# A change to a kernel

A Trainium2 kernel in raw Bass. Each change is traced through the code before it is run; then its result is given, and at the end why.

## The inputs

From the reference program:

~~~python
kernel_name = 'mk_seq_preln_d2_jaxref_r8_32ae03'
~~~

The reference program's inputs, by name, type and shape:

~~~text
L0_attn_x: float32 [8, 256, 256]
L0_attn_W: float32 [256, 256]
L0_attn_g1: float32 [16]
L0_attn_g2: float32 [16]
L0_attn_g3: float32 [16]
L0_ffn_gate_w: float32 [4, 256]
L0_ffn_w1: float32 [4, 512, 256]
L0_ffn_w3: float32 [4, 512, 256]
L0_ffn_w2: float32 [4, 256, 512]
L0_ffn_sw1: float32 [256, 256]
L0_ffn_sw3: float32 [256, 256]
L0_ffn_sw2: float32 [256, 256]
L1_attn_Wk: float32 [256, 256]
L1_attn_Wv: float32 [256, 256]
L1_attn_Wr: float32 [256, 256]
L1_attn_Wo: float32 [256, 256]
L1_attn_tm_k: float32 [1, 1, 256]
L1_attn_tm_v: float32 [1, 1, 256]
L1_attn_tm_r: float32 [1, 1, 256]
L1_attn_time_decay: float32 [256]
L1_attn_time_first: float32 [256]
L1_attn_ln_g: float32 [256]
L1_attn_ln_b: float32 [256]
L1_ffn_gate_w: float32 [8, 256]
L1_ffn_gate_b: float32 [8]
L1_ffn_w1: float32 [8, 512, 256]
L1_ffn_b1: float32 [8, 512]
L1_ffn_w2: float32 [8, 256, 256]
L1_ffn_b2: float32 [8, 256]
~~~

## The kernel

This version passes the check below. Parts that the changes do not touch are left out, as marked.

~~~python
from contextlib import ExitStack, contextmanager
import numpy as np
import concourse.bass as bass
from concourse import mybir
ALU = mybir.AluOpType
ACT = mybir.ActivationFunctionType
F32 = mybir.dt.float32
F32R = mybir.dt.float32r
AX_X = mybir.AxisListType.X
P = 128
B, T, D = 8, 256, 256
TOK = B * T
NT = TOK // P
KB = D // P
S = T // P
# ... lines 16 to 19 left out
def f32(ap):
    return ap.bitcast(F32)
def at_least(eng, semaphore, value):
    if not (isinstance(value, int) and value <= 0):
        eng.wait_ge(semaphore, value)
def upto(value, most):
    return min(value, most) if isinstance(value, int) else value
def split_product(pe, out, lhs, rhs, k_blocks):
    steps = [(a, c, k) for k in range(k_blocks) for a, c in ((0, 0), (0, 1), (1, 0))]
    for n, (a, c, k) in enumerate(steps):
        last = pe.matmul(out, lhs(a, k), rhs(c, k), start=(n == 0), stop=(n == len(steps) - 1))
# ... lines 31 to 33 left out
def shared_memory(nc, ctx):
    m = Names()
    sb = lambda name, shape, dt=F32: ctx.enter_context(nc.sbuf_tensor(name, shape, dt))
    m.x_res = sb("x_res", [P, NT, D])
    m.ident = sb("ident", [P, P])
# ... lines 39 to 51 left out
    m.banks = ctx.enter_context(nc.psum_tensor("banks", [P, 8, 512], F32))
    return m
def attention_phase(nc, m, A, ctx, k, first_inputs):
# ... lines 55 to 59 left out
    sb = lambda name, shape, dt=F32: ctx.enter_context(nc.sbuf_tensor(f"a_{name}", shape, dt))
    sem = lambda name: nc.alloc_semaphore(f"a_{name}")
# ... lines 62 to 84 left out
    (x_rest, wt_here, g_here, w_here, id_zero, id_ready, half_ready, upper_ready, iota_done,
# ... lines 86 to 88 left out
     eps_done, rstd_done, row_done, mean_done, w_ready) = (
        sem(n) for n in
# ... lines 91 to 94 left out
        "eps_done rstd_done row_done mean_done w_ready".split())
    cols_here, sq_first = sem("cols_here"), sem("sq_first")
    x_first = [sem(f"x{b}_here") for b in range(2)]
    first_here = sem("first_here")
    early_normed, early_in, early_turned, early_stored = (
        sem(n) for n in "early_normed early_in early_turned early_stored".split())
    own, early = m.banks[:, 0, :], m.banks[:, 1, :]
    busy = m.banks[:, 7, 0:T]
    squares = lambda b: own if b == 0 else early
    av = lambda n: m.banks[:, 2 + n % 2, 0:T]
    yraw = lambda n: m.banks[:, 2 + n % 2, T:2 * T]
    scores = m.banks[:, 4:8, :].rearrange("p i (s t) -> p i s t", s=S)
# ... lines 107 to 118 left out
    def schedule(w):
# ... lines 120 to 149 left out
        for b in range(B):
            for p in range(NQ):
# ... lines 152 to 162 left out
                if n > 0:
                    w.take_out(n - 1)
                    w.rows(n - 1)
# ... lines 166 to 200 left out
        last = NQ * B - 1
        w.take_out(last)
        w.early_turn(0)
        w.rows(last)
# ... lines 205 to 224 left out
    class Work:
# ... lines 226 to 251 left out
        def rows(self, n): pass
# ... lines 253 to 261 left out
    block = ctx.enter_context(nc.Block())
    @block.sync
    def _(sp):
# ... lines 265 to 282 left out
        for hb, part in enumerate(w2_lo):
            sp.dma_start(f32(part[:]), e_first("w2T", hb)).then_inc(first_here, 16)
# ... lines 285 to 291 left out
    def _(pe):
        class PE(Work):
            def turn_x(self, b):
# ... lines 295 to 297 left out
                for k in range(KB):
                    for s in range(S):
                        last = pe.transpose(early[:, (k * S + s) * P:(k * S + s + 1) * P],
                                            xn[:, s, k * P:(k + 1) * P], m.ident[:])
# ... lines 302 to 326 left out
            def spread(self, b, half):
# ... lines 328 to 330 left out
                for k in range(KB) if half is None else (half,):
                    for s in range(S):
                        at = s * NH + k * NH // KB
                        last = pe.transpose(own[:, k * T + s * P:k * T + (s + 1) * P],
                                            rr_wide[:, at:at + NH // KB, :].rearrange("p h d -> p (h d)"), m.ident[:])
                last.then_inc(rr_in, 1)
            def turn_u(self, b):
                pe.wait_ge(u_ready, whole(b))
                for s in range(S):
                    for k in range(KB):
                        last = pe.transpose(own[:, s * D + k * P:s * D + (k + 1) * P],
                                            ut[:, b % 2, k, s * P:(s + 1) * P], m.ident[:])
                last.then_inc(v_in, 1)
            def score(self, n):
# ... lines 345 to 352 left out
                for s in range(S):
                    for i in range(QH):
                        rows = slice(32 * i, 32 * i + 32)
                        last = pe.matmul(scores[:, i, s, :], qt[rows, b % 2, e, k, s * P:(s + 1) * P],
                                         ut[rows, b % 2, k, :], start=True, stop=True)
                last.then_inc(s_ready, 1)
            def turn_e(self, n):
                if self.maxima:
                    pe.wait_ge(exp_done, 2 * n + 2)
                    for i in range(QH):
                        for s in range(S):
                            for r in range(S):
                                last = pe.transpose(scores[:, i, r, s * P:(s + 1) * P],
                                                    ebuf[:, n % 3, S * i + s, r * P:(r + 1) * P], m.ident[:])
# ... lines 367 to 383 left out
            def rows(self, n):
                pe.wait_ge(outt_ready, n + 1)
                for s in range(S):
                    last = pe.transpose(yraw(n)[:, s * P:(s + 1) * P], outt[:, n % 2, s * P:(s + 1) * P], m.ident[:])
                last.then_inc(yraw_in, 1)
            def turn_y(self, b):
                pe.wait_ge(ytok_done, NQ * b + NQ)
                pe.wait_ge(v_ready, min(b + 3, B))
                for k in range(KB):
                    for s in range(S):
                        last = pe.transpose(own[:, (k * S + s) * P:(k * S + s + 1) * P],
                                            ytok[:, b % 2, s, k * P:(k + 1) * P], m.ident[:])
# ... lines 396 to 405 left out
            def early_turn(self, c):
# ... lines 407 to 409 left out
                for kb in range(KB):
                    for s in range(S):
                        last = pe.transpose(m.banks[:, 4 + c, (kb * S + s) * P:(kb * S + s + 1) * P],
                                            k.xn[:, S * c + s, kb * P:(kb + 1) * P], m.ident[:])
# ... lines 414 to 427 left out
    def _(act):
        class Act(Work):
            def copy_x(self, b):
                act.wait_ge(xt_in, b + 1)
                at_least(act, wt_in, b)
                act.activation(xt[:].rearrange("p k t -> p (k t)"), early, ACT.Copy).then_inc(xt_ready, 1)
            def copy_w(self, b):
# ... lines 435 to 440 left out
                act.activation(wt_x[:, b % 2].rearrange("p k t -> p (k t)"), early, ACT.Copy).then_inc(wt_ready, 1)
            def make_q(self, b, half):
# ... lines 443 to 447 left out
                for e in range(2):
                    last = act.activation(qt[:, b % 2, e, half, :], ut[:, b % 2, half, :], ACT.Copy,
# ... lines 450 to 473 left out
            def turn_e(self, n):
                if self.maxima:
                    act.wait_ge(turned_in, n + 1)
                    at_least(act, av_done, n)
                    act.activation(turned[:], scores.rearrange("p i s t -> p (i s) t"), ACT.Copy).then_inc(turned_ready, 1)
            def take_out(self, n):
                act.wait_ge(av_done, n + 1)
                at_least(act, yraw_in, n - 1)
                act.activation(outt[:, n % 2, :], av(n), ACT.Copy).then_inc(outt_ready, 1)
            def copy_y(self, b):
                act.wait_ge(yt_in, b + 1)
                at_least(act, proj_in, b)
                act.activation(yt[:].rearrange("p k t -> p (k t)"), own, ACT.Copy).then_inc(yt_ready, 1)
            def early_turn(self, c):
                act.wait_ge(early_in, c + 1)
                act.activation(k.xt[:, c].rearrange("p k t -> p (k t)"), m.banks[:, 4 + c, :], ACT.Copy).then_inc(early_turned, 1)
# ... lines 490 to 493 left out
    def _(dve):
        class Dve(Work):
            def __init__(self, maxima):
                self.maxima = maxima
                self.counted, self.steps = 1, 4
# ... lines 499 to 547 left out
            def then(self, ins):
                self.steps += 1
                ins.then_inc(prep, 1)
                dve.wait_ge(prep, self.steps)
# ... lines 552 to 621 left out
        class Start(Dve):
            def __init__(self):
                self.maxima = None
                self.counted = self.steps = 0
# ... lines 626 to 635 left out
        start.then(dve.scalar_tensor_tensor(out=gq[:], in0=g1[:], scalar=float(DH) ** -0.5, in1=g2[:],
                                            op0=ALU.mult, op1=ALU.mult))
        start.then(dve.scalar_tensor_tensor(out=abs_gq[:], in0=gq[:], scalar=-1.0, in1=gq[:], op0=ALU.mult, op1=ALU.max))
# ... lines 639 to 643 left out
    def _(pool):
        class Pool(Work):
# ... lines 646 to 666 left out
            def root(self, b):
                pool.wait_ge(ms_ready, b + 1)
                for half in halves(b):
                    part = lambda tile: tile if half is None else tile.rearrange("p (s k h) -> p k s h", s=S, k=KB)[:, half]
                    pool.tensor_tensor(part(rr[:]), part(ms_eps[:]), part(m.neg_half[:, 0:S * NH]), ALU.pow).then_inc(rr_found, 1)
# ... lines 672 to 696 left out
        pool.memset(m.ident[:], 0.0).then_inc(id_zero, 1)
        pool.memset(m.neg_half[:], -0.5).then_inc(half_ready, 1)
        pool.wait_ge(id_zero, 1)
        pool.affine_select(out=m.ident[:], in_=m.ident[:], compare_op=ALU.not_equal, fill=1.0, base=0,
# ... lines 701 to 703 left out
        pool.affine_select(out=m.upper[:], in_=m.ones[:], compare_op=ALU.is_ge, fill=0.0, base=-1,
                           pattern=[[1, P]], channel_multiplier=-1).then_inc(upper_ready, 1)
        pool.iota(ints["count_up"][:], [[1, P]], base=0, channel_multiplier=0).then_inc(iota_done, 1)
        pool.iota(ints["group_starts"][:], [[P, NT]], base=0, channel_multiplier=0).then_inc(iota_done, 1)
        pool.iota(ints["token"][:], [[0, 2], [P, NT]], base=-TOK, channel_multiplier=1).then_inc(iota_done, 1)
        pool.iota(ints["neg_row"][:], [[0, 1]], base=0, channel_multiplier=-1).then_inc(iota_done, 1)
        pool.iota(ints["f0"][:], [[1, 4]], base=-4, channel_multiplier=0).then_inc(iota_done, 1)
        pool.iota(ints["f1"][:], [[1, 8]], base=-8, channel_multiplier=0).then_inc(iota_done, 1)
        pool.iota(row_i[:], [[0, 1]], base=0, channel_multiplier=1).then_inc(row_done, 1)
        pool.memset(sixteenth[:], 1.0 / DH).then_inc(row_done, 1)
        pool.wait_ge(row_done, 2)
        pool.affine_select(out=sixteenth[:], in_=sixteenth[:], compare_op=ALU.is_ge, fill=0.0, base=0,
                           pattern=[[-DH, 8]], channel_multiplier=1).then_inc(mean_done, 1)
        pool.wait_ge(mean_done, 1)
        pool.affine_select(out=mean_of[:], in_=sixteenth[:], compare_op=ALU.is_ge, fill=0.0, base=DH - 1,
# ... lines 719 to 724 left out
def gate_products(pe, m, k, b):
    for s in range(S):
        at = (S * b + s) * k.experts
        for kb in range(KB):
            last = pe.matmul(m.banks[:, 1, at:at + k.experts], k.turned(b)[:, kb, s * P:(s + 1) * P], k.gate[:, kb, :],
# ... lines 730 to 739 left out
def mixture_memory(nc, v, ctx, side):
    k = Names()
    sb = lambda name, shape, dt=F32: ctx.enter_context(nc.sbuf_tensor(f"{v.tag}_{name}", shape, dt, side=side))
# ... lines 743 to 746 left out
    k.slot_of = sb("slot_of", [P, v.tiles], mybir.dt.uint32)
# ... lines 748 to 751 left out
    k.xn_dram = nc.dram_tensor(f"{v.tag}_xn", [TOK + 1, D], F32).ap()
    k.y_dram = nc.dram_tensor(f"{v.tag}_y", [2 * TOK + v.tiles * P, D], F32).ap()
    return k
def weight_part(nc, v, part, ctx, side):
    sb = lambda name, shape: ctx.enter_context(nc.sbuf_tensor(f"{v.tag}_{name}", shape, F32R, side=side))
    return ([sb(f"w13_{part}{kb}", [P, v.experts, 2 * v.hidden]) for kb in range(KB)],
            [sb(f"w2_{part}{hb}", [P, v.experts, D]) for hb in range(v.hb)])
def weight_units(v, k):
    AT_ONCE = 1024
    parts = []
    for his, los in zip(*k.weights):
        for hi, lo in zip(his, los):
            step = AT_ONCE // hi.shape[2]
            for e in range(0, v.experts, step):
                parts.append((hi[:, e:e + step, :], lo[:, e:e + step, :]))
    k.up_parts, k.all_parts = KB * v.experts * 2 * v.hidden // AT_ONCE, len(parts)
    def take_low(dve, n):
        hi, lo = parts[n]
        dve.wait_ge(k.hi_done, n + 1)
        dve.tensor_tensor(lo, f32(lo), f32(hi), ALU.subtract).then_inc(k.lo_done, 1)
    k.take_low = take_low
    return parts, take_low
class Ranking:
    def __init__(self, nc, m, v, k, ctx):
        E, NTL = v.experts, v.tiles
        I32, F16 = mybir.dt.int32, mybir.dt.float16
        sb = lambda name, shape, dt=F32: ctx.enter_context(nc.sbuf_tensor(f"{v.tag}k_{name}", shape, dt))
        sem = lambda name: nc.alloc_semaphore(f"{v.tag}k_{name}")
        self.m, self.v, self.k = m, v, k
        self.mx, self.oh, self.eq, self.imin = sb("mx", [P, 2, NT]), sb("oh", [P, 2, E, NT]), sb("eq", [P, E, NT]), sb("imin", [P, NT])
        self.lg2, self.both, self.ex = (sb(n, [P, E, NT]) for n in ("lg2", "both", "ex"))
        self.diff, self.ex2, self.total = (sb(n, [P, NT]) for n in ("diff", "ex2", "total"))
        self.count_of, self.before, self.upto_here, self.full, self.rank, self.picked = (
            sb(n, [P, E, NT]) for n in ("count", "before", "upto_here", "full", "rank", "picked"))
        self.zeros = sb("zeros", [P, E * NT])
        self.ne, self.group_end, self.base, self.groups_of = (sb(n, [P, E]) for n in ("ne", "group_end", "base", "groups_of"))
        self.posf, self.pos_i = sb("posf", [P, 2, NT]), sb("pos_i", [P, 2, NT], I32)
        self.tile_i, self.row_i = sb("tile_i", [P, 2 * NT], I32), sb("row_i", [P, 2 * NT], I32)
        self.tile_f, self.row_f, self.token = (sb(n, [P, 2 * NT], F16) for n in ("tile_f", "row_f", "token"))
        self.numbers, self.row_oh = sb("numbers", [P, P, 2 * NT], F16), sb("row_oh", [P, P, 2 * NT], F16)
        self.tile_oh, self.tile_tok = sb("tile_oh", [P, NTL, 2 * NT], F16), sb("tile_tok", [P, NTL, 2 * NT], F16)
        self.tile_plane = sb("tile_plane", [P, NTL, NT], F16)
# ... lines 794 to 802 stand in the diff
        pool.memset(self.zeros[:], 0.0).then_inc(self.zeros_ready, 1)
    def lay_out(self, act):
        act.activation(self.token[:], self.m.token[:], ACT.Copy).then_inc(self.numbered, 1)
        act.activation(self.numbers[:], self.m.count_up[:].unsqueeze(2).broadcast_to([P, P, 2 * NT]),
                       ACT.Copy).then_inc(self.numbered, 1)
    def exponentials(self, act):
        act.wait_ge(self.picks, 1)
        act.activation(self.ex[:], self.eq[:], ACT.Exp).then_inc(self.exponentials_done, 1)
        act.activation(self.ex2[:], self.diff[:], ACT.Exp).then_inc(self.exponentials_done, 1)
    def negate(self, act):
        act.wait_ge(self.tiles_known, 1)
        act.activation(self.tile_plane[:], self.tile_oh[:, :, 0:NT], ACT.Copy, scale=-1.0).then_inc(self.first_plane, 1)
    def count(self, pe):
        flat = self.both[:].rearrange("p e t -> p (e t)")
        pe.wait_ge(self.ranked, 1)
        pe.matmul(self.upto_psum, self.m.upper[:], flat, start=True, stop=True)
        pe.matmul(self.count_psum, self.m.ones[:], flat, start=True, stop=True).then_inc(self.counted, 1)
    def list(self, pe):
# ... lines 821 to 825 left out
        pe.wait_ge(self.first_plane, 1)
# ... lines 827 to 829 left out
        last.then_inc(self.planed, 1)
    def Steps(self, dve):
        return RankSteps(self, dve)
class RankSteps:
    def __init__(self, rank, dve):
        self.k, self.m, self.v, self.t, self.dve, self.done = rank.k, rank.m, rank.v, rank, dve, 0
# ... lines 836 to 839 left out
        self.flat = lambda t: t[:].rearrange("p e t -> p (e t)")
    def then(self, ins):
        self.done += 1
        ins.then_inc(self.t.step, 1)
        self.dve.wait_ge(self.t.step, self.done)
    def choose(self, c):
        t, dve, then, over_e = self.t, self.dve, self.then, self.over_e
# ... lines 847 to 852 left out
        if c == 0:
            then(dve.scalar_tensor_tensor(out=self.flat(t.lg2), in0=t.oh[:, 0].rearrange("p e t -> p (e t)"), scalar=-3e38,
                                          in1=self.flat(self.k.logits), op0=ALU.mult, op1=ALU.add))
# ... lines 856 to 860 left out
    def place(self):
        t, dve, then, over_e, over_t, flat = self.t, self.dve, self.then, self.over_e, self.over_t, self.flat
        dve.wait_ge(t.counted, 1)
        dve.wait_ge(t.zeros_ready, 1)
        then(dve.tensor_copy(flat(t.count_of), t.count_psum))
        then(dve.tensor_tensor_scan(flat(t.upto_here), flat(t.count_of), t.zeros[:], 0.0, ALU.add, ALU.add))
# ... lines 867 to 871 left out
        then(dve.tensor_tensor(t.base[:], t.group_end[:], t.groups_of[:], ALU.subtract))
        then(dve.scalar_tensor_tensor(out=t.base[:], in0=t.base[:], scalar=float(P), in1=t.before[:, :, 0],
                                      op0=ALU.mult, op1=ALU.subtract))
    def positions(self):
        t, dve, then, flat = self.t, self.dve, self.then, self.flat
        then(dve.tensor_tensor(flat(t.rank), t.upto_psum, flat(t.before), ALU.add))
        then(dve.tensor_tensor(t.rank[:], t.rank[:], self.over_t(t.base[:]), ALU.add))
# ... lines 879 to 886 left out
        then(dve.tensor_copy(t.row_f[:], t.row_i[:]))
    def tables(self):
        t, dve, NTL = self.t, self.dve, self.v.tiles
        wide = lambda ap, n: ap[:].unsqueeze(1).broadcast_to([P, n, 2 * NT])
        dve.wait_ge(t.numbered, 2)
        dve.tensor_tensor(t.tile_oh[:], wide(t.tile_f, NTL), t.numbers[:, 0:NTL, :], ALU.is_equal).then_inc(t.tiles_known, 1)
        dve.tensor_tensor(t.row_oh[:], wide(t.row_f, P), t.numbers[:], ALU.is_equal)
        dve.wait_ge(t.tiles_known, 1)
        dve.tensor_tensor(t.tile_tok[:], t.tile_oh[:], wide(t.token, NTL), ALU.mult).then_inc(t.rows_ready, 1)
    def experts(self):
        t, dve, then, E, NTL = self.t, self.dve, self.then, self.v.experts, self.v.tiles
        dve.tensor_scalar(t.neg_spare[:], self.m.count_up[:, 0:NTL], -float(P), self.m.neg_row[:, 0:1], ALU.mult, ALU.add)
        then(dve.tensor_tensor(t.passed[:], t.group_end[:].unsqueeze(1).broadcast_to([P, NTL, E]),
                               self.m.count_up[:, 0:NTL].unsqueeze(2).broadcast_to([P, NTL, E]), ALU.is_le))
        then(dve.tensor_reduce(t.ef[:], t.passed[:], AX_X, ALU.add))
# ... lines 902 to 919 stand in the diff
        if self.v.gated == "all":
            then(dve.tensor_reduce(t.total[:], self.e_last(t.ex[:]), AX_X, ALU.add))
        else:
            then(dve.tensor_scalar(t.total[:], t.ex2[:], 1.0, None, ALU.add))
        then(dve.reciprocal(weight[:, 0, :], t.total[:]))
        then(dve.tensor_tensor(weight[:, 1, :], t.ex2[:], weight[:, 0, :], ALU.mult))
def shared_up(pe, k, banks, turned):
    HS = k.shared_hidden
    for j, bank in enumerate(banks):
        for hb in range(HS // P):
            col = j * HS + hb * P
            for kb in range(KB):
                last = pe.matmul(bank[:, hb * S * P:(hb + 1) * S * P], k.s13[:, kb, col:col + P], turned[:, kb, :],
                                 start=(kb == 0), stop=(kb == KB - 1))
    return last
# ... lines 935 to 938 left out
            last = pe.matmul(result[:, s * D:(s + 1) * D], h[:, hb * S * P + s * P:hb * S * P + (s + 1) * P],
                             k.s2[:, hb, :], start=(hb == 0), stop=(hb == HSB - 1))
    return last
def first_front(nc, m, v, k, ctx, block):
    E, HS = v.experts, k.shared_hidden
    HSB = HS // P
    sb = lambda name, shape, dt=F32: ctx.enter_context(nc.sbuf_tensor(f"{v.tag}r_{name}", shape, dt))
    sem = lambda name: nc.alloc_semaphore(f"{v.tag}r_{name}")
    th, s1, h = (sb(n, [P, 2, HSB * S * P]) for n in ("th", "s1", "h"))
    xn, spare = k.xn, sb("spare", [1, D])
    FRONT = B - LATE
    (xn_ready, xt_in, xt_ready, logits_in, logits_ready, spare_zero, up_done, th_done, s1_done, h_done, down_done, added) = (
        sem(n) for n in "xn_ready xt_in xt_ready logits_in logits_ready spare_zero up_done th_done s1_done h_done "
        "down_done added".split())
    k.stored, k.hi_done, k.lo_done = (sem(n) for n in "stored hi_done lo_done".split())
# ... lines 954 to 959 stand in the diff
    result = m.banks[:, 7, :]
    @block.sync
    def _(sp):
        sp.wait_ge(spare_zero, 1)
        sp.dma_start(k.xn_dram[TOK:TOK + 1], spare[:]).then_inc(k.stored, 16)
        for b in range(EARLY, B):
            sp.wait_ge(xn_ready, b - EARLY + 1)
            sp.dma_start(k.xn_dram[S * P * b:S * P * (b + 1)].rearrange("(s p) d -> p s d", p=P),
                         xn[:, S * b:S * b + S, :]).then_inc(k.stored, 16)
    @block.gpsimd
    def _(pool):
        pool.memset(spare[:], 0.0).then_inc(spare_zero, 1)
        rank.clear(pool)
    @block.tensor
    def _(pe):
        def turn(b):
            pe.wait_ge(xn_ready, b - EARLY + 1)
            at_least(pe, xt_ready, b - EARLY - 1)
            for kb in range(KB):
                for s in range(S):
                    last = pe.transpose(m.banks[:, 2 * (b % 2), (kb * S + s) * P:(kb * S + s + 1) * P],
                                        xn[:, S * b + s, kb * P:(kb + 1) * P], m.ident[:])
# ... lines 982 to 1015 left out
    def _(act):
        def take_x(b):
            act.wait_ge(xt_in, b - EARLY + 1)
            act.activation(k.turned(b).rearrange("p k t -> p (k t)"), m.banks[:, 2 * (b % 2), :], ACT.Copy).then_inc(xt_ready, 1)
        def take_high(n):
            hi, lo = parts[n]
            act.activation(hi, f32(lo), ACT.Copy).then_inc(k.hi_done, 1)
# ... lines 1023 to 1027 left out
        for n in range(3):
            take_high(n)
# ... lines 1030 to 1032 left out
        take_high(3)
        take_high(4)
        tanh(1)
        take_high(5)
        take_high(6)
        take_x(6)
        take_high(7)
        take_x(7)
        take_high(8)
        take_high(9)
# ... lines 1043 to 1046 left out
        take_high(10)
        take_high(11)
# ... lines 1049 to 1053 left out
    def _(dve):
# ... lines 1055 to 1073 left out
        take_low(dve, 0)
        take_low(dve, 1)
        gated(0)
        for n in range(2, 5):
            take_low(dve, n)
        gated(1)
        add(0)
        for n in range(5, 10):
            take_low(dve, n)
        gated(2)
        dve.wait_ge(logits_in, B - EARLY)
        dve.tensor_copy(k.logits[:], m.banks[:, 1, 0:NT * E].rearrange("p (t e) -> p e t", e=E)).then_inc(logits_ready, 1)
        dve.wait_ge(logits_ready, 1)
        steps = rank.Steps(dve)
        steps.choose(0)
        steps.choose(1)
        steps.pair()
        add(1)
        gated(3)
        add(2)
        steps.place()
        steps.positions()
        gated(4)
        add(3)
# ... lines 1098 to 1104 stand in the diff
        steps.weigh()
        add(5)
def second_front(nc, m, v, k, ctx, block):
    E = v.experts
    sem = lambda name: nc.alloc_semaphore(f"{v.tag}r_{name}")
    logits_ready = sem("logits_ready")
# ... lines 1111 to 1177 stand in the diff
                          k.gate_b[:].unsqueeze(2).broadcast_to([P, E, NT]), ALU.add).then_inc(logits_ready, 1)
        dve.wait_ge(logits_ready, 1)
        steps = rank.Steps(dve)
        steps.choose(0)
        steps.choose(1)
        steps.pair()
        steps.place()
# ... lines 1185 to 1196 stand in the diff
    sb = lambda name, shape, dt=F32: ctx.enter_context(nc.sbuf_tensor(f"{v.tag}x_{name}", shape, dt))
    sem = lambda name: nc.alloc_semaphore(f"{v.tag}x_{name}")
    xt_hi, xt_lo = sb("xt_hi", [P, 2, KB * P], F32R), sb("xt_lo", [P, 2, KB * P], F32R)
    th, s1, h = (sb(n, [P, 2, HID]) for n in ("th", "s1", "h"))
    if v.lin_bias:
        hb1 = sb("hb1", [P, 2, 2 * HID])
    ht_hi, ht_lo = sb("ht_hi", [P, 2, HID], F32R), sb("ht_lo", [P, 2, HID], F32R)
    xg = sb("xg", [P, GB, D])
    yout = sb("yout", [P, YB, D])
    (xt_in_psum, xth, xtl, up_done, hb1_done, th_done, s1_done, h_done, ht_in_psum, hth, htl, down_done, y_done) = (
        sem(n) for n in
        "xt_in_psum xth xtl up_done hb1_done th_done s1_done h_done ht_in_psum hth htl down_done y_done".split())
    up_read = hb1_done if v.lin_bias else h_done
    gathered = [sem(f"gathered{z}") for z in range(GB)]
    scattered = [sem(f"scattered{z}") for z in range(YB)]
    r_loaded, decay_grown, sign_done, r_edges = (sem(n) for n in "r_loaded decay_grown sign_done r_edges".split())
    PREPARE_FROM = 4
    U = 2 * HID // 512
    up_banks = lambda t: m.banks[:, U * (t % 2):U * (t % 2) + U, :].rearrange("p b n -> p (b n)")
    glu = lambda t: up_banks(t)[:, 0:HID]
    lin = lambda t: up_banks(t)[:, HID:2 * HID]
    x_turned = lambda t: m.banks[:, 4 + t % 2, 0:D]
    h_turned = m.banks[:, 6, 0:HID]
    y_banks = (7, 3) if U == 1 else (7,)
    y_psum = lambda t: m.banks[:, y_banks[t % len(y_banks)], 0:D]
# ... lines 1222 to 1227 left out
        w.turn_x(2)
        for t in range(NTL):
            if t + 1 < NTL:
                w.up(t + 1)
            if t + 2 < NTL:
                w.pick(t + 2)
            w.turn_h(t)
            if t + 3 < NTL:
                w.turn_x(t + 3)
            if t > 0:
                w.down(t - 1)
        w.down(NTL - 1)
    @block.gpsimd
    def _(pool):
        def gather(t):
# ... lines 1243 to 1249 stand in the diff
            gather(t)
        for t in range(NTL + SCATTER_LAG):
            if t + GB < NTL:
# ... lines 1253 to 1258 stand in the diff
            if r and t == SCATTER_LAG:
                pool.memset(r.cen_other[:], -1.0 / D)
                pool.memset(r.mean_of[:], 1.0 / D).then_inc(r_edges, 1)
                pool.wait_ge(r_edges, 1)
                pool.tensor_tensor(r.cen_same[:], m.ident[:], r.mean_of[:], ALU.subtract)
        for z in range(YB):
            pool.wait_ge(scattered[z], 16 * ((NTL - z + YB - 1) // YB))
    if r:
        @block.sync
        def _(sp):
            column = lambda name: A[name].rearrange("(k p) -> p k", p=P)
            sp.wait_ge(y_done, 1)
            for i, n in enumerate("kvr"):
                sp.dma_start(r.tm[:, i, :], column(f"tm_{n}"), allow_slow_non_contiguous=True).then_inc(r_loaded, 16)
            for t, n in ((r.decay, "time_decay"), (r.first, "time_first"), (r.gain, "ln_g"), (r.shift, "ln_b")):
# ... lines 1274 to 1277 left out
    @block.tensor
    def _(pe):
        class PE:
            expert = {}
            def turn_x(self, t):
                pe.wait_ge(gathered[t % GB], 16 * (t // GB + 1))
                at_least(pe, xtl, t - 1)
                for kb in range(KB):
                    last = pe.transpose(x_turned(t)[:, kb * P:(kb + 1) * P], xg[:, t % GB, kb * P:(kb + 1) * P], m.ident[:])
                last.then_inc(xt_in_psum, 1)
            def pick(self, t):
                self.expert[t] = pe.value_load(k.expert_of[0:1, t:t + 1], min_val=0, max_val=v.experts - 1)
            def up(self, t):
                e = bass.ds(self.expert[t], 1)
                pe.wait_ge(xth, t + 1)
# ... lines 1293 to 1300 stand in the diff
                    steps = [(kb, c, a) for kb in range(KB) for c in range(2) for a in range(2 - c)]
                    for i, (kb, c, a) in enumerate(steps):
                        last = pe.matmul(out, xt[a][:, t % 2, kb * P:(kb + 1) * P], k.weights[c][0][kb][:, e, cols],
                                         start=(i == 0), stop=(i == len(steps) - 1))
                last.then_inc(up_done, 1)
            def turn_h(self, t):
                if t == 0:
                    for semaphore, value in k.all_known:
                        pe.wait_ge(semaphore, value)
                pe.wait_ge(h_done, t + 1)
                at_least(pe, htl, t)
                for hb in range(HB):
                    last = pe.transpose(h_turned[:, hb * P:(hb + 1) * P], h[:, t % 2, hb * P:(hb + 1) * P], m.ident[:])
                last.then_inc(ht_in_psum, 1)
            def down(self, t):
# ... lines 1316 to 1322 left out
                steps = [(hb, c, a) for hb in range(HB) for c in range(2) for a in range(2 - c)]
                for i, (hb, c, a) in enumerate(steps):
                    last = pe.matmul(y_psum(t), ht[a][:, t % 2, hb * P:(hb + 1) * P], k.weights[c][1][hb][:, e, :],
                                     start=(i == 0 and not v.lin_bias), stop=(i == len(steps) - 1))
# ... lines 1327 to 1330 left out
    def _(act):
        class Act:
            def pick(self, t): pass
            def turn_x(self, t):
                act.wait_ge(xt_in_psum, t + 1)
                at_least(act, up_done, t - 1)
                act.activation(xt_hi[:, t % 2, :], x_turned(t), ACT.Copy).then_inc(xth, 1)
# ... lines 1338 to 1348 left out
            def turn_h(self, t):
                act.wait_ge(ht_in_psum, t + 1)
                at_least(act, down_done, t - 1)
                act.activation(ht_hi[:, t % 2, :], h_turned, ACT.Copy, scale=0.5).then_inc(hth, 1)
                if v.lin_bias and t + 1 < NTL:
                    self.tanh(t + 1)
            def down(self, t):
                act.wait_ge(down_done, t + 1)
                at_least(act, scattered[t % YB], 16 * (t // YB))
                act.activation(yout[:, t % YB, :], y_psum(t), ACT.Copy).then_inc(y_done, 1)
# ... lines 1359 to 1425 left out
def planes_phase(nc, m, v, k, out, ctx, block):
    sb = lambda name, shape, dt=F32: ctx.enter_context(nc.sbuf_tensor(f"{v.tag}c_{name}", shape, dt))
    sem = lambda name: nc.alloc_semaphore(f"{v.tag}c_{name}")
    y = sb("y", [P, 2, NT, D])
    here = [[sem(f"here{c}{b}") for b in range(B)] for c in range(2)]
    first_added, added, stored = (sem(n) for n in "first_added added stored".split())
    rows = lambda dram, b: dram[S * P * b:S * P * (b + 1)].rearrange("(s p) d -> p s d", p=P)
    def all_scattered(eng):
        for semaphore, value in zip(k.scattered, k.scatters):
            eng.wait_ge(semaphore, value)
    @block.scalar
    def _(act):
        all_scattered(act)
        for b in range(B):
            act.dma_start(y[:, 1, S * b:S * b + S, :], rows(k.y_dram[TOK:2 * TOK], b)).then_inc(here[1][b], 16)
# ... lines 1441 to 1453 left out
    def _(sp):
        all_scattered(sp)
        for b in range(B):
            sp.dma_start(y[:, 0, S * b:S * b + S, :], rows(k.y_dram[0:TOK], b)).then_inc(here[0][b], 16)
        for b in range(B):
            sp.wait_ge(added, b + 1)
            sp.dma_start(rows(out, b), m.x_res[:, S * b:S * b + S, :]).then_inc(stored, 16)
        sp.wait_ge(stored, 16 * B)
def rwkv_memory(nc, ctx):
    EB = KB
    r = Names()
    sb = lambda name, shape, dt=F32: ctx.enter_context(nc.sbuf_tensor("r_" + name, shape, dt))
# ... lines 1466 to 1472 left out
def rwkv_phase(nc, m, r, k, ctx, block, A, first, v, later):
# ... lines 1474 to 1476 left out
    sb = lambda name, shape, dt=F32: ctx.enter_context(nc.sbuf_tensor("r_" + name, shape, dt))
    sem = lambda name: nc.alloc_semaphore("r_" + name)
# ... lines 1479 to 1499 left out
    done = {n: sem(n) for n in names.split()}
    here = [[sem(f"here{c}{b}") for b in range(B)] for c in range(2)]
    later_here, bias_here, bias_zero, bias_high, bias_low = (
        sem(n) for n in "later_here bias_here bias_zero bias_high bias_low".split())
    flat = lambda t: t.rearrange("p e t -> p (e t)")
    top, k_in = kt[:, 1], kt[:, 0, :, 0:T]
    bank = lambda n: m.banks[:, n, :]
# ... lines 1507 to 1509 left out
    s_th, s_s1, s_h = (lambda z: flat(rel[:, z])), (lambda z: flat(less[:, z])), (lambda z: flat(ex[:, z]))
    def schedule(w):
# ... lines 1512 to 1517 left out
        w.weigh(0)
# ... lines 1519 to 1523 left out
        w.weigh(1)
# ... lines 1525 to 1531 left out
        w.weigh(2)
# ... lines 1533 to 1540 left out
        for b in range(B):
# ... lines 1542 to 1564 left out
            if b + 3 < B:
                w.weigh(b + 3)
# ... lines 1567 to 1589 left out
        for step in (w.centre, w.square, w.gate, w.shift, w.add_shift, w.project, w.deviate, w.vary):
            step(B - 1)
# ... lines 1592 to 1602 left out
    class Work:
# ... lines 1604 to 1608 left out
        def weigh(self, b): pass
# ... lines 1610 to 1637 left out
    def _(sp):
        for semaphore, value in zip(k.scattered, k.scatters):
            sp.wait_ge(semaphore, value)
        e_first = lambda name, j: A[name].rearrange("e (k p) n -> p e k n", p=P)[:, :, j, :]
        wide = lambda name, rows: A[name].rearrange("(o e) n -> o e n", o=1).broadcast_to([rows, *A[name].shape])
        w13_lo, w2_lo = later.weights[1]
        flat_stage = r.w_stage[0:2].rearrange("p i k n -> p (i k n)").rearrange("p (e n) -> p e n", n=D)
        for b in range(B):
            at_least(sp, done["added"], b + 1 - YB)
            for c in range(2):
                plane = k.y_dram[c * TOK + S * P * b:c * TOK + S * P * (b + 1)]
# ... lines 1649 to 1662 left out
        sp.dma_start(later.xn_dram[TOK:TOK + 1], spare[:]).then_inc(done["late_stored"], 16)
# ... lines 1664 to 1670 left out
    def _(pe):
        class PE(Work):
# ... lines 1673 to 1677 left out
            def turn(self, b):
                pe.wait_ge(done["xn_ready"], b + 1)
                at_least(pe, done["xt_ready"], b)
                for kb in range(KB):
                    for s in range(S):
                        last = pe.transpose(bank(0)[:, (kb * S + s) * P:(kb * S + s + 1) * P],
                                            xn[:, s, kb * P:(kb + 1) * P], m.ident[:])
# ... lines 1685 to 1731 left out
            def late_turn(self, c):
# ... lines 1733 to 1737 left out
                for kb in range(KB):
                    for s in range(S):
                        last = pe.transpose(late_bank(c)[:, (kb * S + s) * P:(kb * S + s + 1) * P],
                                            late_x(c)[:, s, kb * P:(kb + 1) * P], m.ident[:])
# ... lines 1742 to 1755 left out
    def _(act):
        class Act(Work):
# ... lines 1758 to 1762 left out
            def weigh(self, b):
                act.wait_ge(here[1][b], 16)
                for s in range(S):
                    y_t = y[:, 1, b % YB * S + s, :]
                    last = act.activation(y_t, y_t, ACT.Copy, scale=k.weight[:, 1, S * b + s:S * b + s + 1])
                last.then_inc(done["second_weighed"], 1)
# ... lines 1769 to 1776 left out
            def take_x(self, b):
                act.wait_ge(done["xt_in_psum"], b + 1)
                at_least(act, done["v_done"], b - 1)
                act.activation(xt[:, b % 2, :, 1:T + 1], bank(0).rearrange("p (k t) -> p k t", k=KB),
                               ACT.Copy).then_inc(done["xt_ready"], 1)
            def products(self, b):
                act.wait_ge(done["r_done"], b + 1)
                at_least(act, done["s1_done"], b)
                act.activation(flat(th[:]), bank(3), ACT.Tanh, scale=0.5).then_inc(done["th_done"], 1)
# ... lines 1786 to 1788 left out
                act.activation(flat(s1[:, b % 2]), flat(th[:]), ACT.Copy, bias=1.0).then_inc(done["s1_done"], 1)
                act.wait_ge(done["k_done"], b + 1)
                at_least(act, done["less_done"], b)
                act.activation(k_in, bank(1).rearrange("p (e t) -> p e t", e=EB), ACT.Copy).then_inc(done["k_ready"], 1)
# ... lines 1793 to 1798 left out
                act.activation(flat(vs[:]), bank(2), ACT.Copy).then_inc(done["v_ready"], 1)
            def square(self, b):
                act.wait_ge(done["centred"], b + 1)
                at_least(act, done["var_done"], b)
                act.activation(flat(sq[:]), bank(4), ACT.Square).then_inc(done["sq_done"], 1)
# ... lines 1804 to 1824 left out
            def late_turn(self, c):
                act.wait_ge(done["late_in"], c + 1)
                at_least(act, done["late_logits"], c - 1)
                act.activation(xt[:, c % 2, :, 1:T + 1], late_bank(c).rearrange("p (k t) -> p k t", k=KB),
                               ACT.Copy).then_inc(done["late_xt"], 1)
# ... lines 1830 to 1832 left out
    def _(dve):
        class Dve(Work):
# ... lines 1835 to 1900 left out
                def then(ins, name):
                    ins.then_inc(done[name], 1)
                    dve.wait_ge(done[name], b + 1)
# ... lines 1904 to 1911 left out
            def gate(self, b):
# ... lines 1913 to 1916 left out
                dve.tensor_tensor(flat(rw[:]), bank(4), flat(s1[:, b % 2]), ALU.mult).then_inc(done["rw_done"], 1)
# ... lines 1918 to 1993 left out
def build_program(nc, A, out):
    with ExitStack() as ctx:
        m = shared_memory(nc, ctx)
# ... lines 1997 to 1999 left out
        with ExitStack() as kept, ExitStack() as shared, ExitStack() as weights:
            k = mixture_memory(nc, first, ctx, "left")
# ... lines 2002 to 2010 left out
    before = nc.snapshot_sems()
# ... lines 2012 to 2015 left out
def first_weights(nc, v, k, ctx, shared, early):
    sb = lambda name, shape: ctx.enter_context(nc.sbuf_tensor(f"{v.tag}_{name}", shape, F32, side="right"))
    k.shared_hidden = 256
    k.gate = sb("gate", [P, KB, v.experts])
    stays = lambda name, shape: shared.enter_context(nc.sbuf_tensor(f"{v.tag}_{name}", shape, F32))
    k.s13, k.s2 = stays("s13", [P, KB, 2 * k.shared_hidden]), stays("s2", [P, k.shared_hidden // P, D])
    late_xt = stays("late_turned", [P, LATE, KB, S * P])
    k.weights = [None, weight_part(nc, v, "lo", ctx, "right")]
    left = lambda name, shape: early.enter_context(nc.sbuf_tensor(f"{v.tag}_{name}", shape, F32))
    k.xn, k.xt = left("rows_normed", [P, NT, D]), left("rows_turned", [P, B - LATE, KB, S * P])
    k.turned = lambda b: k.xt[:, b] if b < B - LATE else late_xt[:, b - B + LATE]
def first_layer(nc, m, v, k, weights, early, all_inputs, later_inputs, later_v, kept):
    with phase(nc) as scope:
        k.weights[0] = weight_part(nc, v, "hi", weights, "right")
        block = scope.enter_context(nc.Block())
# ... lines 2031 to 2038 left out
        later.weights = [None, weight_part(nc, later_v, "lo", kept, "right")]
        rwkv_phase(nc, m, r, k, scope, block, later_inputs, v, later_v, later)
    return later
def second_layer(nc, m, v, k, out):
    with phase(nc) as scope:
        k.weights[0] = weight_part(nc, v, "hi", scope, "left")
        block = scope.enter_context(nc.Block())
# ... lines 2046 to 2050 left out
def laid_out(inputs):
# ... lines 2052 to 2054 left out
    a = {
        "L0_attn_x": i["L0_attn_x"].reshape(TOK, D),
# ... lines 2057 to 2073 left out
def kernel(**inputs):
# ... lines 2075 to 2080 left out
    out = nc.dram_tensor("out_x", (TOK, D), F32, kind="ExternalOutput").ap()
# ... lines 2082 to 2084 left out
~~~

## The check

Each version is built for the chip and then run in the instruction-level simulator with its race detector on. The run must end, and the outputs must be finite and agree with the reference within bounds. A version can fail by a data race, a semaphore race, a deadlock, NaN or inf, wrong values, a read of memory that it has not written, or a refusal by the build. The simulator fills memory that was never written with NaN and refuses most reads of bytes that still belong to an earlier tile.

## Change 1, to the kernel above

~~~diff
--- before.py
+++ after.py
@@ -794,9 +794,10 @@
         self.passed, self.ef = sb("passed", [P, NTL, E]), sb("ef", [P, NTL])
         self.unused, self.neg_spare = sb("unused", [P, NTL]), sb("neg_spare", [P, NTL])
         (self.step, self.exponentials_done, self.picks, self.ranked, self.rows_ready, self.counted, self.named, self.planed,
-         self.zeros_ready, self.tiles_known, self.first_plane, self.numbered) = (
+         self.zeros_ready, self.tiles_known, self.first_plane, self.numbered, self.slotted) = (
             sem(n) for n in "step exponentials_done picks ranked rows_ready counted named planed "
-            "zeros_ready tiles_known first_plane numbered".split())
+            "zeros_ready tiles_known first_plane numbered slotted".split())
+        k.tables_read, k.slots_known = (self.planed, 1), (self.slotted, 1)
         self.upto_psum, self.count_psum = m.banks[:, 0, 0:E * NT], m.banks[:, 1, 0:E * NT]
         self.named_psum, self.plane_psum = m.banks[:, 2, 0:NTL], m.banks[:, 0, 0:NTL]
     def clear(self, pool):
@@ -902,18 +903,20 @@
         then(dve.tensor_scalar(t.ef[:], t.ef[:], float(E - 1), None, ALU.min))
         then(dve.tensor_copy(self.k.expert_of[:], t.ef[:]))
         self.k.experts_known = (t.step, self.done)
-    def rows(self):
+    def tokens(self):
         t, dve, then, k = self.t, self.dve, self.then, self.k
         dve.wait_ge(t.named, 1)
         then(dve.tensor_scalar(k.token_of[:], t.named_psum, float(TOK), None, ALU.add))
+        k.tokens_known = (t.step, self.done)
+    def slots(self):
+        t, dve, then, k = self.t, self.dve, self.then, self.k
         then(dve.scalar_tensor_tensor(out=t.unused[:], in0=t.named_psum, scalar=0.0, in1=t.neg_spare[:],
                                       op0=ALU.is_equal, op1=ALU.mult))
         dve.wait_ge(t.planed, 1)
         then(dve.scalar_tensor_tensor(out=t.unused[:], in0=t.plane_psum, scalar=float(TOK), in1=t.unused[:],
                                       op0=ALU.mult, op1=ALU.subtract))
-        then(dve.scalar_tensor_tensor(out=k.slot_of[:], in0=t.unused[:], scalar=2.0 * TOK, in1=t.named_psum,
-                                      op0=ALU.add, op1=ALU.add))
-        k.rows_known = (t.step, self.done)
+        dve.scalar_tensor_tensor(out=k.slot_of[:], in0=t.unused[:], scalar=2.0 * TOK, in1=t.named_psum,
+                                 op0=ALU.add, op1=ALU.add).then_inc(t.slotted, 1)
     def weigh(self):
         t, dve, then, weight = self.t, self.dve, self.then, self.k.weight
         dve.wait_ge(t.exponentials_done, 2)
@@ -954,6 +957,7 @@
     k.all_stored = 16 * (B - EARLY + 1)
     rank = Ranking(nc, m, v, k, ctx)
     parts, take_low = weight_units(v, k)
+    k.up_known = ((k.hi_done, k.up_parts), (k.lo_done, k.up_parts))
     k.all_known = ((k.hi_done, k.all_parts), (k.lo_done, k.all_parts))
     glu = lambda c: m.banks[:, 3 + 2 * (c % 2), :]
     lin = lambda c: m.banks[:, 4 + 2 * (c % 2), :]
@@ -1098,7 +1102,8 @@
         steps.tables()
         gated(5)
         steps.experts()
-        steps.rows()
+        steps.tokens()
+        steps.slots()
         take_low(dve, 10)
         take_low(dve, 11)
         add(4)
@@ -1111,67 +1116,71 @@
     k.stored, k.hi_done, k.lo_done = None, sem("hi_done"), sem("lo_done")
     rank = Ranking(nc, m, v, k, ctx)
     parts, take_low = weight_units(v, k)
-    AT_ROWS, BEFORE_LIST = 2, 2
-    down_parts = parts[k.up_parts:]
-    down_high, down_left, down_low, neg_zero, neg_ready = (
-        sem(n) for n in "down_high down_left down_low neg_zero neg_ready".split())
-    k.all_known = ((down_high, len(down_parts)), (down_low, len(down_parts)))
-    neg_ident = ctx.enter_context(nc.sbuf_tensor(f"{v.tag}r_neg_ident", [P, P], F32))
-    flat = lambda part: f32(part).rearrange("p e n -> p (e n)")
-    left = lambda n: (m.banks[:, 4:6, :] if n == 1 else m.banks[:, 6:8, :]).rearrange("p b n -> p (b n)")
+    BY_PRODUCT = 2
+    down_parts, side_parts = parts[k.up_parts:], parts[k.up_parts - BY_PRODUCT:k.up_parts]
+    PLAIN = k.up_parts - BY_PRODUCT
+    left_parts = down_parts + side_parts
+    left_high, left_made, left_low, neg_zero, neg_ready = (
+        sem(n) for n in "left_high left_made left_low neg_zero neg_ready".split())
+    k.up_known = ((k.hi_done, PLAIN), (k.lo_done, PLAIN), (left_low, len(left_parts)))
+    k.all_known = ((left_high, len(left_parts)), (left_low, len(left_parts)))
+    neg_ident = ctx.enter_context(nc.sbuf_tensor(f"{v.tag}r_neg_ident", [P, P], F32R))
+    flat = lambda part: part.rearrange("p e n -> p (e n)")
+    left = lambda n: m.banks[:, 6 - 2 * (n % 2):8 - 2 * (n % 2), :].rearrange("p b n -> p (b n)")
     @block.gpsimd
     def _(pool):
         rank.clear(pool)
-        pool.memset(neg_ident[:], 0.0).then_inc(neg_zero, 1)
+        pool.memset(f32(neg_ident[:]), 0.0).then_inc(neg_zero, 1)
         pool.wait_ge(neg_zero, 1)
-        pool.affine_select(out=neg_ident[:], in_=neg_ident[:], compare_op=ALU.not_equal, fill=-1.0, base=0,
+        pool.affine_select(out=neg_ident[:], in_=f32(neg_ident[:]), compare_op=ALU.not_equal, fill=-1.0, base=0,
                            pattern=[[-1, P]], channel_multiplier=1).then_inc(neg_ready, 1)
     @block.tensor
     def _(pe):
         def take_left(n):
-            hi, lo = down_parts[n]
-            pe.wait_ge(down_high, n + 1)
-            at_least(pe, down_low, (0, 0, 1, 3)[n])
+            hi, lo = left_parts[n]
+            pe.wait_ge(left_high, n + 1)
+            at_least(pe, left_low, n - 1)
             for half in range(2):
                 cols = slice(512 * half, 512 * half + 512)
-                pe.matmul(left(n)[:, cols], m.ident[:], flat(lo)[:, cols], start=True, stop=False)
+                pe.matmul(left(n)[:, cols], m.ident[:], f32(flat(lo))[:, cols], start=True, stop=False)
                 last = pe.matmul(left(n)[:, cols], neg_ident[:], flat(hi)[:, cols], start=False, stop=True)
-            last.then_inc(down_left, 1)
+            last.then_inc(left_made, 1)
         rank.count(pe)
         pe.wait_ge(neg_ready, 1)
-        for n in range(BEFORE_LIST):
+        for n in range(len(down_parts)):
             take_left(n)
         rank.list(pe)
-        for n in range(BEFORE_LIST, len(down_parts)):
+        for n in range(len(down_parts), len(left_parts)):
             take_left(n)
     @block.scalar
     def _(act):
         def take_high(n):
             hi, lo = parts[n]
             act.activation(hi, f32(lo), ACT.Copy).then_inc(k.hi_done, 1)
-        def down_to_high(n):
-            hi, lo = down_parts[n]
-            act.activation(hi, f32(lo), ACT.Copy).then_inc(down_high, 1)
-        def down_to_low(n):
-            act.wait_ge(down_left, n + 1)
-            act.activation(down_parts[n][1].rearrange("p e n -> p (e n)"), left(n), ACT.Copy).then_inc(down_low, 1)
+        def left_to_high(n):
+            hi, lo = left_parts[n]
+            act.activation(hi, f32(lo), ACT.Copy).then_inc(left_high, 1)
+        def left_to_low(n):
+            act.wait_ge(left_made, n + 1)
+            act.activation(flat(left_parts[n][1]), left(n), ACT.Copy).then_inc(left_low, 1)
         act.preload_act_table(ACT.Exp)
-        down_to_high(0)
-        down_to_high(1)
+        left_to_high(0)
+        left_to_high(1)
         rank.lay_out(act)
         rank.exponentials(act)
-        down_to_high(2)
-        down_to_low(0)
-        down_to_high(3)
-        take_high(0)
-        down_to_low(1)
+        left_to_high(2)
+        left_to_high(3)
+        left_to_low(0)
+        left_to_high(4)
+        left_to_low(1)
         rank.negate(act)
-        for n in range(1, 5):
+        left_to_low(2)
+        left_to_high(5)
+        left_to_low(3)
+        for n in range(PLAIN):
             take_high(n)
-        down_to_low(2)
-        for n in range(5, k.up_parts):
-            take_high(n)
-        down_to_low(3)
+        left_to_low(4)
+        left_to_low(5)
     @block.vector
     def _(dve):
         dve.tensor_tensor(k.logits[:], m.banks[:, 3, 0:NT * E].rearrange("p (t e) -> p e t", e=E),
@@ -1185,12 +1194,12 @@
         steps.positions()
         steps.tables()
         steps.experts()
-        for n in range(AT_ROWS):
+        steps.weigh()
+        steps.tokens()
+        take_low(dve, 0)
+        steps.slots()
+        for n in range(1, PLAIN):
             take_low(dve, n)
-        steps.rows()
-        for n in range(AT_ROWS, k.up_parts):
-            take_low(dve, n)
-        steps.weigh()
 def expert_phase(nc, m, v, k, ctx, block, A, r):
     HB, NTL, HID = v.hb, v.tiles, v.hidden
     GB, YB, SCATTER_LAG = 6, 8, 3
@@ -1243,7 +1252,10 @@
             at_least(pool, xt_in_psum, t - GB + 1)
             pool.indirect_dma_start(xg[:, t % GB, :], None, k.xn_dram,
                                     bass.IndirectOffsetOnAxis(ap=k.token_of[:, t:t + 1], axis=0)).then_inc(gathered[t % GB], 16)
-        pool.wait_ge(*k.rows_known)
+        pool.wait_ge(*k.tokens_known)
+        pool.wait_ge(*k.tables_read)
+        if r:
+            pool.wait_ge(*k.slots_known)
         if k.stored:
             pool.wait_ge(k.stored, k.all_stored)
         for t in range(GB):
@@ -1253,6 +1265,8 @@
                 gather(t + GB)
             if t >= SCATTER_LAG:
                 done = t - SCATTER_LAG
+                if done == 0 and not r:
+                    pool.wait_ge(*k.slots_known)
                 pool.wait_ge(y_done, done + 1)
                 pool.indirect_dma_start(k.y_dram, bass.IndirectOffsetOnAxis(ap=k.slot_of[:, done:done + 1], axis=0),
                                         yout[:, done % YB, :], None).then_inc(scattered[done % YB], 16)
@@ -1293,8 +1307,8 @@
                 pe.wait_ge(xtl, t + 1)
                 at_least(pe, up_read, t - 1)
                 if t == 0:
-                    pe.wait_ge(k.hi_done, k.up_parts)
-                    pe.wait_ge(k.lo_done, k.up_parts)
+                    for semaphore, value in k.up_known:
+                        pe.wait_ge(semaphore, value)
                 xt = (xt_hi, xt_lo)
                 for u in range(U):
                     out, cols = up_banks(t)[:, u * 512:(u + 1) * 512], slice(u * 512, (u + 1) * 512)
~~~

### Trace

1. The diff, hunk by hunk.
 - Ranking gains semaphore `slotted`, plus `k.tables_read = (planed, 1)` and `k.slots_known = (slotted, 1)`.
 - `rows` splits into `tokens` (writes `k.token_of`, sets `k.tokens_known`) and `slots` (writes `k.slot_of`, increments `slotted`).
 - `first_front` gains `k.up_known` and calls `tokens()` then `slots()`.
 - `second_front`: six `left_parts` (four down, two up) go through PE with `left(n)` in banks 6:8 for even n and 4:6 for odd n. `neg_ident` becomes F32R. `left_high`, `left_made` and `left_low` replace the `down_*` semaphores.
 - The DVE tail of `second_front` is reordered: weigh, tokens, take_low(0), slots, remaining take_low.
 - `expert_phase`: gathers wait on `tokens_known` and `tables_read`. Scatters without `r` wait on `slots_known`. `up(0)` waits on the pairs in `up_known`.

2. Split of rows. `tokens` reads `named_psum` (bank 2) after `dve.wait_ge(t.named, 1)`. `slots` rereads it, then waits `planed` before `plane_psum` (bank 0). The last `slots` instruction increments `slotted` instead of `step`, so `self.done` counts only real `then` calls. `weigh` in `first_front` comes after and counts on. In `second_front` `weigh` precedes `tokens`, and its `step` values continue likewise. `tokens_known` is recorded right after the `then`, so its value is that of the token write. Consistent.

3. Who else reads the table banks after the earlier release? Could `up(0)` write bank 0 while `slots` reads `plane_psum` there? In the second layer `up(0)` waits `(k.lo_done, PLAIN)`. The last of those increments is issued by DVE after `slots`, whose bank 0 reader has already been waited for by `then`. The final `slots` instruction reads bank 2. DVE is a strict FIFO, and the later `take_low` increments fire after it. With `r`, the pool waits `slots_known` before the first gather, which puts the first layer's reads before `turn_x(0)`. Both orderings hold.

4. Sizes. `AT_ONCE = 1024`. The old `(0, 0, 1, 3)[n]` indexes four down parts, so hb*E*256/1024 = 4 and hb*E = 16. Then up_parts = 2*E*2*128*hb/1024 = 8, giving PLAIN = 6 and six left parts. Each is 1024 fp32 columns, two banks, in halves of 512. A matmul half fits one 2 KiB bank.

5. Operands of `take_left`. The first matmul is F32 by F32 (`m.ident[:]`, `f32(flat(lo))`) and the second F32R by F32R (`neg_ident[:]`, `flat(hi)`). `neg_ident` is cleared through `f32(...)`, then `affine_select` writes the whole tile with an F32R output; `pe.wait_ge(neg_ready, 1)` covers it. The hi values were written as F32R by the ACT copy, so multiplying by -1 loses nothing. `flat(left_parts[n][1])` is an F32R output of an ACT copy, like `hi`. No illegal operand is visible.

6. Is there a cycle between PE and ACT? PE n=0: left_high >= 1. n=1: 2. n=2: left_high 3, left_low 1. n=3: left_high 4, left_low 2. ACT issues high 0, 1, 2, 3, low 0, high 4, low 1, negate, low 2, high 5, low 3. low(0) needs left_made 1, already possible; low(1) needs 2. `negate` needs `tiles_known` from DVE `tables`, which waits on `numbered` from `lay_out`, issued earlier. `list` needs `first_plane`, set by `negate`. n=4 needs left_high 5 and left_low 3; n=5 needs left_high 6 and left_low 4. low(4) and low(5) then need left_made 5 and 6. No cycle.

7. Reuse of banks inside the front. take_left(4) rewrites 6:8 last used by n=2, with left_low >= 3, so low(2) has finished. take_left(5) rewrites 4:6 last used by n=3, with left_low >= 4. Within the six, each reuse is covered.

8. What leaves the front in those banks? For n=5, `6 - 2 * (5 % 2)` = 4, so `left(5)` is banks 4 and 5. Its reader is ACT `left_to_low(5)`, the very last ACT instruction of the front, after six `take_high` and `left_to_low(4)`. Next on PE in the expert phase, `x_turned = lambda t: m.banks[:, 4 + t % 2, 0:D]`: `turn_x(0)` writes bank 4 and `turn_x(1)` bank 5. Does anything make `turn_x(0)` wait for left_low = 6?

9. `turn_x(0)` is printed whole: `pe.wait_ge(gathered[t % GB], 16 * (t // GB + 1))` gives gathered[0] >= 16, and `at_least(pe, xtl, t - 1)` with -1 gives no wait. The gather waits for `tokens_known` (DVE step) and `tables_read` (planed, in PE's `list`); `k.stored` is None here. `planed` is raised before take_left(4). `tokens` needs only `named` and earlier DVE work. None follows from `left_low` 5 or 6.

10. Could `up_known` close it? It contains `(left_low, 6)`, but sits in `up(0)`, which waits `xth >= 1`, and `xth` comes from ACT's copy of `turn_x(0)`'s result. So `turn_x(0)` must be issued on PE before `up(0)` and cannot inherit its wait. ACT executing low(5) before its own `turn_x` orders ACT only; it does not hold back PE.

11. The older layout escaped: n=1 alone used 4:6, and take_left(3) waited `down_low` >= 3, after low(1), ahead of `turn_x`. The last parts were in 6:8, where `h_turned` (bank 6) is guarded by `all_known` in `turn_h(0)`. Here low(4), in 6:8, keeps that guard; low(5), in 4:6, has none.

12. Consequence: a PE write of bank 4 and an ACT read of banks 4 and 5 are unordered, on the same partitions. The Trainium skill's PSUM page says two engines on one bank and quadrant at once raise a collision, and that guarding must be by bank. The gather may be ready while ACT still runs its six `take_high`, so the overlap is also plausible in time. Lines 1222 to 1227 and 1327 to 1330 are left out; the verdict rests on the printed `turn_x`.

13. Forecast: everything else examined is ordered, and the schedule has no cycle. The fault met first should be the unordered pair `left_to_low(5)` against `turn_x(0)` in bank 4 (and `turn_x(1)` in bank 5), a data race expected to be reported before any corrupted low weight reaches the output.

Verdict before the run: it fails with a data race (chance of passing: 9 in 100).

### Result

The version failed with a data race.

~~~text
PsumBankConflict: PSUM bank conflict (core 0): Activation READ(banks) and the earlier PE WRITE(banks) both use PSUM bank 4, partitions 0-31, and nothing orders them: the earlier instruction is PE instruction #2565 and engine Activation is only synchronized with PE instructions through #2563.
Prior Instruction I-12933 :  PE Matmult out=[dt.float32@banks_set+2176:[[4096, 128], [1, 128]]] in=[dt.float32@ident_set:[[128, 128], [1, 128]], dt.float32@f1x_xg_set+128:[[1536, 128], [1, 128]]] start_tensor_calc=True stop_tensor_calc=True is_transpose=True tile_size=(128, 128) tile_position=(0, 0)  update:S[f1x_xt_in_psum]++1
Current Instruction I-12497 : ACT Activation wait:S[f1r_left_made]>=6 out=[dt.float32r@f1_w13_lo1_set+3072:[[4096, 128], [1, 1024]]] in=[dt.float32@banks_set+2048:[[4096, 128], [1, 1024]], 0, 1, 0] func=ActivationFunctionType.Copy  update:S[f1r_left_low]++1
~~~

## Trying a fix

Step 12 found this pair: PE #2565 is `turn_x(0)` writing `banks_set+2176`, in bank 4; Activation I-12497, waiting `left_made` >= 6, is `left_to_low(5)` reading banks 4 and 5. PE must wait for `left_low` = 6 before leaving the front, which covers `turn_x(1)` too.

~~~diff
--- before.py
+++ after.py
@@ -1153,4 +1153,5 @@
         for n in range(len(down_parts), len(left_parts)):
             take_left(n)
+        pe.wait_ge(left_low, len(left_parts))
     @block.scalar
     def _(act):
~~~

The sixth `left_low` increment comes from `left_to_low(5)`, so PE's new wait puts both bank reads before every `turn_x`. ACT needs only the six `left_made` increments, all issued ahead of the wait, so no cycle arises. No count or space changes. The remaining risk is a second fault hidden by the first, in the `slots` reads of banks 0 and 2 or in the F32R products; the printed orderings cover these. Chance of passing: 88 in 100.

The patched version passed the check.

The run confirms that PE's wait for `left_low` 6 orders the bank 4 pair and brings no deadlock; the patched version was not run on a chip. It cures the fault and gives up the overlap of `turn_x(0)` with the last ACT copies. The forecast's "ACT needs only the six `left_made` increments" is false: ACT also waits for `picks` and `tiles_known`, but PE passes `first_plane` first, so no cycle follows.

## Why change 1 failed

The deciding rule is from the Trainium skill's PSUM page: two engines on one bank and quadrant at the same time collide, so they must be ordered. Before the change, the wait in `take_left(3)` ordered the last reader of banks 4 and 5 ahead of `turn_x`. A chip would be harmed whenever the two overlap, or when `turn_x(0)` overwrites the remainder before ACT reads it (not run).

The trace in hindsight. The forecast of the change was right, and steps 8 to 10 decided it. The recounts hold: four down parts give hb*E = 16, with eight up parts and PLAIN 6; the message's row of 4096 for `w13_lo1` agrees, and its offset 3072 is the last up part, n = 5. The message settles the bank 4 pair. It does not name the bank 5 pair of `turn_x(1)`, which stays likely, since the place of `turn_x(1)` in the schedule is left out. For bank 4, `xth` itself places `turn_x(0)` before `up(0)`; that no left-out line makes PE wait for `left_to_low(5)` before `turn_x(0)` is shown by the message, which says that nothing orders the pair. The patched version passed with one added wait, so no other fault that the check can see and that this wait does not cure too was hidden behind this one.

To carry over. When a change adds a late user of a PSUM bank at the end of a phase, find the next phase's first writer of that bank and check that its own waits, or earlier ones on its engine, and not those of a later instruction, cover the last reader.
